# A change to a kernel

A Trainium2 kernel in Tile for eight cores. Each change is traced through the code before it is run; then its result is given, and at the end why.

## The inputs

From the reference program:

~~~python
kernel_name = 'mk_hybrid_d1_jaxref_r4_d2869d'
~~~

The reference program's inputs, by name, type and shape, before any split over the cores:

~~~text
L0_attn_a_x: bfloat16 [2, 1024, 512]
L0_attn_a_w_in: bfloat16 [2560, 512]
L0_attn_a_w_out: bfloat16 [512, 512]
L0_attn_b_Wq1: bfloat16 [512, 512]
L0_attn_b_Wq2: bfloat16 [512, 512]
L0_attn_b_Wk: bfloat16 [512, 512]
L0_attn_b_Wv: bfloat16 [512, 512]
L0_attn_b_Wlam: bfloat16 [512, 16]
L0_attn_b_Wo: bfloat16 [512, 512]
L0_ffn_w_gate_up: bfloat16 [4096, 512]
L0_ffn_w_proj: bfloat16 [512, 2048]
~~~

## The kernel

This version passes the check below. Parts that the changes do not touch are left out, as marked.

~~~python
import numpy as np
from concourse import mybir
import concourse.bass as bass
AF = mybir.ActivationFunctionType
ALU = mybir.AluOpType
AX = mybir.AxisListType
BF = mybir.dt.bfloat16
F32 = mybir.dt.float32
F16 = mybir.dt.float16
I32 = mybir.dt.int32
GROUPS = [list(range(8))]
RMS_EPS = 1.1920928955078125e-07
LN_EPS = 1e-5
NEG = -1.0e30
SCALE = 1.0 / float(np.sqrt(32.0))
def input_shard_spec():
    return {
        "L0_attn_a_x": ("core_a", ("core_b", "hbm"), None),
        "L0_attn_a_w_out": (("core_a", "core_b", "hbm"), None),
        "L0_ffn_w_gate_up": (("core_a", "core_b", "hbm"), None),
        "L0_ffn_w_proj": (None, ("core_a", "core_b", "hbm")),
    }
def bc(ap, shape):
    return ap.to_broadcast(shape)
class K:
    pass
def zipped(*gens):
    gens = list(gens)
    while gens:
        for g in list(gens):
            if next(g, 1) is not None:
                gens.remove(g)
RSQ = 64.0 / 9.0
def rsqrt(k, x, y, t, w):
    vec = k.nc.vector
    vec.tensor_scalar(y.bitcast(I32), x.bitcast(I32), -0.5, float(0x5F3759DF), ALU.mult, ALU.add)
    yield
    if x.shape[-1] == 1:
        vec.tensor_scalar(t, y, y, x, ALU.mult, ALU.mult)
        yield
        vec.scalar_tensor_tensor(w, t, -10.0 / 3.0, t, ALU.add, ALU.mult)
        yield
        vec.scalar_tensor_tensor(y, w, 5.0, y, ALU.add, ALU.mult)
        yield
        return
    vec.tensor_mul(t, y, y)
    yield
    vec.tensor_mul(t, t, x)
    yield
    vec.tensor_scalar(w, t, 0.375, -1.25, ALU.mult, ALU.add)
    yield
    vec.tensor_mul(w, w, t)
    yield
    vec.scalar_tensor_tensor(y, w, 1.875, y, ALU.add, ALU.mult)
    yield
def layernorm(k, pool, src, xn, name):
    vec = k.nc.vector
    st = pool.tile([128, 6], F32, name=name + "_st")
    mv = pool.tile([128, 2], F32, name=name + "_mv")
    s = pool.tile([128, 4], F32, name=name + "_s")
    vec.bn_stats(st[:], src)
    yield
    vec.bn_aggr(mv[:], st[:])
    yield
    vec.tensor_scalar(s[:, 0:1], mv[:, 1:2], LN_EPS, RSQ, ALU.add, ALU.mult)
    yield
    yield from rsqrt(k, s[:, 0:1], s[:, 1:2], s[:, 2:3], s[:, 3:4])
    vec.tensor_scalar(xn, src, mv[:, 0:1], s[:, 1:2], ALU.subtract, ALU.mult)
    yield
def transpose_tokens(k, psp, xn, dst, copy, name):
    nc = k.nc
    tp = psp.tile([128, 4, 128], F16, name=name + "_tp", tag="tp")
    for c in range(4):
        nc.tensor.transpose(tp[:, c, :], xn[:, c * 128:(c + 1) * 128], k.identh[:])
    copy(dst, tp[:])
class Quant:
    def __init__(self, k, pool, w, ng, name):
        self.k, self.w, self.ng = k, w, ng
        self.s = pool.tile([128, ng], F32, name=name + "_s")
        self.sc = pool.tile([128, ng], BF, name=name + "_sc")
        self.thr = pool.tile([128, ng], F32, name=name + "_thr")
        self.A = pool.tile([128, ng, 64], BF, name=name + "_A")
        self.T = pool.tile([128, ng, 64], BF, name=name + "_T")
        self.S = pool.tile([128, ng, 64], BF, name=name + "_S")
    def scales(self):
        self.k.nc.vector.tensor_reduce(self.s[:], self.w, axis=AX.X, op=ALU.add, apply_absolute_value=True)
        yield
        yield from self.thresholds()
    def scales_scalar(self):
        for g in range(self.ng):
            self.k.nc.scalar.activation(self.A[:, g, :], self.w[:, g, :], AF.Abs, accum_out=self.s[:, g:g + 1])
    def thresholds(self):
        vec = self.k.nc.vector
        vec.tensor_scalar(self.sc[:], self.s[:], 1.0 / 64.0, 1e-8, ALU.mult, ALU.max)
        yield
        vec.tensor_single_scalar(self.thr[:], self.sc[:], 0.501953125, ALU.mult)
        yield
        vec.tensor_single_scalar(self.thr[:].bitcast(I32), self.thr[:].bitcast(I32), -65536, ALU.bitwise_and)
        yield
    def spread(self):
        pool = self.k.nc.gpsimd
        pool.tensor_copy(self.T[:], bc(self.thr[:].unsqueeze(2), [128, self.ng, 64]))
        pool.tensor_copy(self.S[:], bc(self.sc[:].unsqueeze(2), [128, self.ng, 64]))
    def words(self, ap):
        return ap.rearrange("p g f -> p (g f)").bitcast(I32)
    def magnitude(self):
        self.k.nc.vector.tensor_single_scalar(self.words(self.A[:]), self.words(self.w), 0x7FFF7FFF, ALU.bitwise_and)
    def compare(self):
        self.k.nc.vector.tensor_tensor(self.T[:], self.A[:], self.T[:], ALU.is_gt)
    def scale(self, eng):
        eng.tensor_mul(self.T[:], self.T[:], self.S[:])
    def sign(self):
        self.k.nc.vector.scalar_tensor_tensor(self.words(self.T[:]), self.words(self.w), -2147450880, self.words(self.T[:]), ALU.bitwise_and, ALU.bitwise_or)
def warm(k, psp, n):
    ps = psp.tile([128, 512], F32, name="warm_ps", tag="mm")
    for _ in range(n):
        k.nc.tensor.matmul(ps[:], k.ident[:], bc(k.zeros[:].unsqueeze(1), [128, 4, 128]), start=True, stop=True)
class FFN:
    def __init__(self, k, pool):
        self.k, self.pool, self.pend = k, pool, []
        self.xt = [pool.tile([128, 4, 128], F16, name=f"f_xt{t}") for t in range(2)]
        self.h = [[pool.tile([128, 2, 128], BF, name=f"f_h{i}_{t}") for t in range(2)] for i in range(8)]
        self.hs = [[pool.tile([128, 2, 128], BF, name=f"f_hs{i}_{t}") for t in range(2)] for i in range(8)]
        self.ms = pool.tile([128, 2, 4], F32, name="f_ms")
        self.tiles = [(i, 4 * (i % 4) + 2 * (i // 4) + hb, hb) for i in range(8) for hb in range(2)]
    def transpose(self, psp, xn, t, copy):
        transpose_tokens(self.k, psp, xn, self.xt[t][:], copy, f"f{t}")
    def square(self, keep=0):
        while len(self.pend) > keep:
            i, t = self.pend.pop(0)
            self.k.nc.scalar.activation(self.hs[i][t][:], self.h[i][t][:], AF.Square)
    def hidden(self, psp, i, t):
        self.activate(i, t, self.multiply(psp, i, t))
    def multiply(self, psp, i, t):
        k, nc = self.k, self.k.nc
        j, R = i // 4, i % 4
        ps = psp.tile([128, 4, 128], F32, name="f_gu", tag="mm")
        for gu in range(2):
            for hb in range(2):
                for c in range(4):
                    nc.tensor.matmul(ps[:, 2 * gu + hb, :], k.wg[j][:, R + 4 * gu, c, hb * 128:(hb + 1) * 128], self.xt[t][:, c, :], start=(c == 0), stop=(c == 3))
        return ps
    def activate(self, i, t, ps):
        nc = self.k.nc
        th = self.pool.tile([128, 2, 128], BF, name="f_th", bufs=3)
        sg = self.pool.tile([128, 2, 128], BF, name="f_sg", bufs=3)
        nc.scalar.activation(th[:], ps[:, 0:2], AF.Tanh, scale=0.5)
        self.square(1)
        nc.vector.scalar_tensor_tensor(sg[:], th[:], 1.0, ps[:, 0:2], ALU.add, ALU.mult)
        nc.vector.tensor_mul(self.h[i][t][:], sg[:], ps[:, 2:4])
        self.pend.append((i, t))
    def project(self, psp, t, finish, split=False, mid=None, sums=3):
        for n, _ in enumerate(self.project_steps(psp, t, finish, split, sums)):
            if n == 3 and mid:
                mid()
    def project_steps(self, psp, t, finish, split=False, sums=3):
        k, nc, ms = self.k, self.k.nc, self.ms[:, t]
        po = psp.tile([128, 512], F32, name="f_po", tag="mm")
        def part(c0, c1, n0, n1):
            for n, (i, w, hb) in list(enumerate(self.tiles))[n0:n1]:
                nc.tensor.matmul(po[:, c0:c1], self.h[i][t][:, hb, :], k.wp[:, w // 2, (w % 2) * 512 + c0:(w % 2) * 512 + c1], start=(n == 0), stop=(n == 15))
        for n in range(4):
            if n == sums:
                self.square()
                pss = psp.tile([128, 1], F32, name="f_ss", tag="tp")
                for m, (i, w, hb) in enumerate(self.tiles):
                    nc.tensor.matmul(pss[:], self.hs[i][t][:, hb, :], k.onesc[:], start=(m == 0), stop=(m == 15))
                nc.vector.tensor_scalar(ms[:, 0:1], pss[:], RSQ / 2048.0, RSQ * 4.0 * RMS_EPS, ALU.mult, ALU.add)
                zipped(rsqrt(k, ms[:, 0:1], ms[:, 1:2], ms[:, 2:3], ms[:, 3:4]))
                yield
            if n < 3:
                part(0, 256 if split else 512, 4 * n, 4 * n + 4)
                yield
        if split:
            part(0, 256, 12, 16)
            finish(po, ms[:, 1:2], 0, 256)
            po = psp.tile([128, 512], F32, name="f_po", tag="st")
# ... lines 178 to 182 left out
SHIFT_FIRST, SHIFT = 0.0, 40.0
LIFT = (SHIFT - SHIFT_FIRST) / SCALE
def attention_units():
    def piece(kt, pq, off):
        r0 = (kt + 1 - pq) // 2
        return (kt, r0, off, (4 - r0) * 128)
    def expand(us, b, pq):
        return [(b, pq, pr, [piece(kt, pq, off) for kt, off in u]) for u in us for pr in range(2)]
    early = [[(0, 0)], [(2, 0), (6, 384)]]
    late = {0: [[(1, 0), (5, 384)], [(4, 0), (3, 256)]], 1: [[(0, 0)], [(1, 0)], [(2, 0), (6, 384)], [(3, 0), (7, 384)], [(4, 0), (5, 256)]]}
    first = [expand(us, b, 0) for us, b in ((early, 0), (early, 1), (late[0], 0), (late[0], 1))]
    second = [[u for u in expand(late[1], b, 1) if u[2] == pr] for b in range(2) for pr in range(2)]
    return sum(first, []), sum(second, [])
class Attention:
    def __init__(self, k, sp, psp, q_r, k_r, km, v_r, y_s, bufs):
# ... lines 198 to 204 left out
        self.rall = sp.tile([128, 2, 2, 2, 4, 2], F32, name="rall")
        self.bad = sp.tile([128, 2, 32], BF, name="bad")
        self.flag = sp.tile([1, 2], I32, name="flag")
# ... lines 208 to 213 left out
    def scores(self, u):
# ... lines 215 to 220 left out
        s = self.st[u] = self.psp.tile([128, 2, 512], F32, name="st", tag="st", bufs=3)
# ... lines 222 to 234 left out
    def probs(self, u):
        nc, k = self.k.nc, self.k
        b, pq, pr, pieces = self.units[u]
        s, n = self.st.pop(u), sum(x[3] for x in pieces)
        p = self.P[u] = self.bufs.pop(0)
        nc.scalar.activation(p[:, :, 0:n], s[:, :, 0:n], AF.Exp, scale=SCALE, bias=k.nshift[:])
        if u < self.plain and pieces[0][0]:
            for kt, r0, off, m in pieces:
                d = p[:, :, off:off + 128]
                nc.gpsimd.affine_select(out=d, in_=d, pattern=[[0, 2], [1, 128]], compare_op=ALU.is_ge, fill=0.0, base=0, channel_multiplier=-1)
    def values(self, last, count):
        nc = self.k.nc
        while self.todo and self.todo[0] <= last and count:
# ... lines 248 to 252 left out
            if start:
                self.acc[g] = self.psp.tile([128, 4, 2, 33], F32, name="acc", tag="mm" if pr and not pq else "acc", bufs=1)
# ... lines 255 to 268 left out
    def combine(self, b, pq, pr):
        vec, sp, a = self.k.nc.vector, self.sp, self.acc[b, pq, pr]
        ra = self.rall[:, pq, b, pr]
        vec.reciprocal(ra, a[:, :, :, 32])
        y = sp.tile([128, 4, 2, 32], F32, name=f"yp{pr}", tag=f"yp{pr}", bufs=2)
# ... lines 274 to 277 left out
        r = sp.tile([128, 4, 2], F32, name="r", tag="r", bufs=2)
# ... lines 279 to 281 left out
    def done(self, pq):
        return not any(self.units[u][1] == pq for u in self.todo)
    def check(self, pq):
        vec = self.k.nc.vector
        rv = self.rall[:, pq].rearrange("p b q r i -> p (b q r i)")
        vec.tensor_single_scalar(self.bad[:, 0], rv, 1e32, ALU.is_gt)
        vec.scalar_tensor_tensor(self.bad[:, 1], rv, 1e-35, self.bad[:, 0], ALU.is_lt, ALU.add)
    def count(self, pq, pf):
        k = self.k
        k.nc.tensor.matmul(pf, k.onesc[:], self.bad[:, 1], start=True, stop=True)
        k.nc.vector.tensor_reduce(self.flag[:, pq:pq + 1], pf, axis=AX.X, op=ALU.max)
def attention_true_max(k, tc, sp, big, wq, wk, score_tiles, pt, acc, q_r, k_r, v_r, y, pq):
    nc = k.nc
    qb, kb = wk[:, 0:1024].bitcast(F16), wk[:, 1024:2048].bitcast(F16)
    ss, mask = wq[:, 0:2048].bitcast(F32), wk[:, 2048:3072]
    vb = sp.tile([128, 4, 132], BF, name="vb")
    lb = sp.tile([128, 4, 2], BF, name="lb")
    yb = sp.tile([128, 4, 64], BF, name="yb")
# ... lines 300 to 302 left out
    with tc.For_i(0, 2, name="batch") as b:
        nc.vector.tensor_copy(qb.rearrange("p (r f) -> p r f", r=4), q_r[:, bass.ds(b * 4, 4), :])
        nc.vector.tensor_copy(kb.rearrange("p (r f) -> p r f", r=4), k_r[:, bass.ds(b * 4, 4), :])
        nc.vector.tensor_copy(vb[:], v_r[:, bass.ds(b * 4, 4), 0:132])
        nc.vector.tensor_copy(lb[:], v_r[:, bass.ds(b * 4, 4), 132 + 2 * pq:134 + 2 * pq])
        with tc.For_i(0, 4, name="tile") as t:
            qt = sp.tile([128, 128], F16, name="qt")
            nc.vector.tensor_copy(qt[:], qb[:, bass.ds(t * 256 + pq * 128, 128)])
            nc.vector.tensor_copy(mask, wide[:, bass.ds(896 - pq * 128 - t * 256, 1024)])
            nm = sp.tile([128, 1], F32, name="nm")
            for j in range(4):
                for hf in range(2):
                    cols = slice(hf * 512, hf * 512 + 512)
                    nc.tensor.matmul(score_tiles[hf], qt[32 * j:32 * j + 32, :], kb[32 * j:32 * j + 32, cols], start=True, stop=True, tile_position=(32 * j, 0))
                    nc.vector.tensor_add(ss[:, cols], score_tiles[hf], mask[:, cols])
                nc.vector.tensor_reduce(nm[:], ss, axis=AX.X, op=ALU.max, negate=True)
                nc.vector.tensor_single_scalar(nm[:], nm[:], SCALE, ALU.mult)
                nc.scalar.activation(p, ss, AF.Exp, scale=SCALE, bias=nm[:])
                for kt in range(8):
                    nc.tensor.transpose(pt[:, kt * 128:kt * 128 + 128], p[:, kt * 128:kt * 128 + 128], k.ident[:])
                nc.scalar.copy(ps, pt)
                for kt in range(8):
                    c = (2 * (kt % 2) + j // 2) * 33
                    nc.tensor.matmul(acc[:, j, :], ps[:, kt * 128:kt * 128 + 128], vb[:, kt // 2, c:c + 33], start=(kt == 0), stop=(kt == 7))
            r = sp.tile([128, 4], F32, name="r")
            nc.vector.reciprocal(r[:], acc[:, :, 32])
            nc.vector.tensor_mul(r[:, 2:4].unsqueeze(1), r[:, 2:4].unsqueeze(1), lb[:, bass.ds(t, 1), :])
            yn = sp.tile([128, 4, 32], F32, name="yn")
            nc.vector.tensor_mul(yn[:], acc[:, :, 0:32], bc(r[:].unsqueeze(2), [128, 4, 32]))
            yt = sp.tile([128, 64], BF, name="yt")
            nc.vector.tensor_sub(yt[:], yn[:, 0:2].rearrange("p a f -> p (a f)"), yn[:, 2:4].rearrange("p a f -> p (a f)"))
            nc.vector.tensor_copy(yb[:, bass.ds(t, 1), :], yt[:].unsqueeze(1))
        nc.vector.tensor_copy(y[:, bass.ds(b * 4, 4), :], yb[:])
def kernel(tc, ins, outs):
    nc = tc.nc
# ... lines 338 to 341 left out
    pid = nc.partition_id()
    vec, act, pool, pe = nc.vector, nc.scalar, nc.gpsimd, nc.tensor
    with tc.sbuf_pool(name="const", bufs=1) as cp:
        ident = cp.tile([128, 128], BF, name="ident")
        identh = cp.tile([128, 128], F16, name="identh")
        ones = cp.tile([128, 128], BF, name="ones")
        zeros = cp.tile([128, 128], BF, name="zeros")
        half = cp.tile([128, 1], F32, name="half")
        nshift = cp.tile([128, 1], F32, name="nshift")
        lift = cp.tile([128, 2, 128], BF, name="lift")
        k.onesc = cp.tile([128, 1], BF, name="onesc")
        selw = cp.tile([128, 28], BF, name="selw")
        selT = cp.tile([16, 512], BF, name="selT")
        k.ident, k.identh, k.zeros, k.nshift, k.lift = ident, identh, zeros, nshift, lift
        k.wg = [cp.tile([128, 8, 4, 256], BF, name=f"wg{j}") for j in range(2)]
        k.wp = cp.tile([128, 8, 1024], BF, name="wp")
        x2 = [cp.tile([128, 512], F32, name=f"x2_{t}") for t in range(2)]
        x3 = [cp.tile([128, 512], F32, name=f"x3_{t}") for t in range(2)]
        wpr = cp.tile([128, 4, 256], BF, name="wpr")
        Qp = Quant(k, cp, wpr[:].rearrange("p c (g f) -> p (c g) f", f=64), 16, "qp")
        wqn = cp.tile([128, 2, 4, 512], BF, name="wqn")
        wkn = cp.tile([128, 4, 512], BF, name="wkn")
        pT = cp.tile([128, 2, 512], BF, name="pT")
        xt0 = [cp.tile([128, 512], BF, name=f"xt0_{t}") for t in range(2)]
        fp = cp
        if True:
            sched = tc.manual_schedule()
# ... lines 369 to 373 left out
            class PS:
                @staticmethod
                def tile(shape, dt, name, tag):
                    return psp.tile(shape, dt, name=name, tag=tag, bufs=2 if tag == "tp" else 6)
            wir = {y: sp.tile([64, 512], BF, name=f"wir{y}") for y in (3,)}
            wirr = sp.tile([64, 5, 512], BF, name="wirr")
            wor = sp.tile([64, 512], BF, name="wor")
            wgr = cp.tile([128, 4, 512], BF, name="wgr")
            order = (3, 1, 2, 0, 4, 5)
            winS = {y: sp.tile([128, 4, 64], BF, name=f"winS{y}") for y in order}
            winG = {y: sp.tile([128, 8, 4, 64], BF, name=f"winG{y}") for y in order}
            def fl(t):
                return t[:].rearrange("p c f -> p (c f)")
# ... lines 387 to 395 left out
            first = sp.tile([128, 1], F32, name="first")
            act.activation(first[:], k.onesc[:], AF.Exp)
            pool.memset(ones[:], 1.0)
            pool.affine_select(out=ident[:], in_=ones[:], pattern=[[-1, 128]], compare_op=ALU.is_equal, fill=0.0, base=0, channel_multiplier=1)
# ... lines 400 to 402 left out
            pool.memset(zeros[:], 0.0)
            d1 = [sp.tile([128, 8, 64], F32, name=f"d1_{i}") for i in range(2)]
            pool.affine_select(out=selw[:], in_=ones[:, 0:28], pattern=[[-32, 28]], compare_op=ALU.is_ge, fill=0.0, base=12 * 32, channel_multiplier=1)
            pool.affine_select(out=selw[:], in_=selw[:], pattern=[[32, 28]], compare_op=ALU.is_ge, fill=0.0, base=31 - 12 * 32, channel_multiplier=-1)
            pool.memset(selT[:], 1.0)
            pool.affine_select(out=selT[:], in_=selT[:], pattern=[[1, 512]], compare_op=ALU.is_ge, fill=0.0, base=0, channel_multiplier=-32)
            pool.affine_select(out=selT[:], in_=selT[:], pattern=[[-1, 512]], compare_op=ALU.is_ge, fill=0.0, base=31, channel_multiplier=32)
            cw = tc.collective(replica_groups=GROUPS, shared_outs=[winG[y][:] for y in order], sems=6, stream="w")
            cc_ = cw.__enter__()
            def send(y):
                n_ = order.index(y)
                src = wor[:] if y == 5 else wir[3][:] if y == 3 else wirr[:, y, :]
                tp = PS.tile([128, 4, 64], BF, name="wtp", tag="tp")
                for kk in range(4):
                    pe.transpose(tp[:, kk, :], src[:, kk * 128:(kk + 1) * 128], ident[0:64, 0:64])
                act.copy(winS[y][:], tp[:])
                inc = cc_.remote_dma_broadcast_einops(winG[y][:].rearrange("p r c f -> p r (c f)"), winS[y][:].rearrange("p c f -> p (c f)"), remote_sem=cc_.sems[n_], repeat="R p f -> S p R f")
                cc_.wait_inc(cc_.sems[n_], inc, acquire=[winG[y][:]])
            warm(k, PS, 4)
            send(3)
            warm(k, PS, 3)
            send(1)
            send(2)
            warm(k, PS, 7)
            xn = [sp.tile([128, 512], F16, name=f"l0_xn{t}") for t in range(2)]
            xnT = sp.tile([128, 4, 256], F16, name="l0_xt")
            zipped(*[layernorm(k, sp, xt0[t][:], xn[t][:], f"l0_{t}") for t in range(2)])
            transpose_tokens(k, PS, xn[0], xnT[:, :, 0:128], act.copy, "l0a")
            transpose_tokens(k, PS, xn[1], xnT[:, :, 128:256], vec.tensor_copy, "l0b")
            def proj(y):
                ph = []
                for hf in range(2):
                    ps = PS.tile([128, 2, 256], F32, name=f"pj{y}", tag="mm")
                    ph.append(ps)
                    for c in range(2):
                        for kk in range(4):
                            for h in range(2):
                                pe.matmul(ps[64 * h:64 * h + 64, c, :], winG[y][:, 2 * (2 * hf + c) + h, kk, :], xnT[:, kk, :], start=(kk == 0), stop=(kk == 3), tile_position=(0, 64 * h))
                return ph
            Qg = [Quant(k, (sp, cp)[j], wgr[:, 2 * j:2 * j + 2].rearrange("p c (g f) -> p (c g) f", f=64), 16, f"qg{j}") for j in range(2)]
            pa = proj(3)
            zipped(Qg[0].scales())
            Qg[0].spread()
            def fill0():
                Qg[0].magnitude()
                yield
                Qg[1].magnitude()
                yield
                Qg[0].compare()
                yield
            zipped(Qg[1].scales(), fill0())
            for d in d1:
                pool.memset(d[:], 0.0)
            def halves(shape, dt, name):
                return [sp.tile(shape, dt, name=f"{name}{i}") for i in range(2)]
            a = halves([128, 8, 64], F32, "a")
            pre = halves([128, 8, 64], F32, "pre")
            wgt = halves([128, 512], F32, "wgt")
            L = halves([128, 8, 64], F32, "L")
            kt = halves([128, 512], BF, "kt")
            v = halves([128, 512], BF, "v")
            for i in range(2):
                act.activation(fl(a[i]), fl(pa[i]), AF.Tanh, scale=0.5, bias=1.0)
                act.activation(fl(a[i]), fl(a[i]), AF.Identity, scale=0.5, bias=half[:])
            for y in (0, 4, 5):
                send(y)
            cw.__exit__(None, None, None)
            Qg[0].scale(pool)
            Qg[1].spread()
            pk = proj(1)
            for i in range(2):
                act.activation(kt[i][:], fl(pk[i]), AF.Tanh)
            pv = proj(2)
            for i in range(2):
                act.copy(v[i][:], fl(pv[i]))
            act.dma_start(out=wpr[:], in_=ins["L0_ffn_w_proj"].rearrange("(c p) d -> p c d", p=128))
            act.dma_start(out=wkn[:], in_=ins["L0_attn_b_Wk"].rearrange("(c p) d -> p c d", p=128))
            for i in range(2):
                vec.tensor_scalar(fl(a[i]), fl(a[i]), 0.6, 0.9995, ALU.max, ALU.min)
                vec.tensor_copy(d1[i][:, :, 0:1], a[i][:, :, 0:1])
                vec.memset(a[i][:, :, 0:1], 0.0)
                vec.tensor_tensor_scan(fl(pre[i]), fl(a[i]), fl(d1[i]), 0.0, ALU.mult, ALU.add)
                vec.tensor_scalar(wgt[i][:], fl(pre[i]), 1e6, 1.0, ALU.mult, ALU.min)
            cs = sp.tile([128, 32], F32, name="cs")
            pq = proj(0)
            q = halves([128, 2, 256], BF, "q")
            qs = halves([128, 2, 256], BF, "qs")
            for i in range(2):
                act.activation(qs[i][:], pq[i][:], AF.Square)
                act.copy(q[i][:], pq[i][:])
            pg = proj(4)
            pm = PS.tile([128, 2, 16], F32, name="pm", tag="tp")
            for tt in range(2):
                for c in range(4):
                    pe.matmul(pm[:, tt, :], qs[c // 2][:, c % 2, tt * 128:(tt + 1) * 128], selw[:, 12 - 4 * c:28 - 4 * c], start=(c == 0), stop=(c == 3))
            mq = sp.tile([128, 32], F32, name="mq")
            rq = halves([128, 32], F32, "rq")
            rw = sp.tile([128, 32], F32, name="rw")
            rqb = sp.tile([128, 32], BF, name="rqb")
            def state(i):
                vec.tensor_mul(kt[i][:], kt[i][:], v[i][:])
                yield
                vec.tensor_mul(wgt[i][:], kt[i][:], wgt[i][:])
                yield
                vec.tensor_tensor_scan(fl(L[i]), fl(a[i]), wgt[i][:], 0.0, ALU.mult, ALU.add)
                yield
                vec.tensor_copy(cs[:, 8 * i:8 * i + 8], pre[i][:, :, 63])
                vec.tensor_copy(cs[:, 16 + 8 * i:24 + 8 * i], L[i][:, :, 63])
                yield
            def rms():
                vec.tensor_scalar(mq[:], pm[:].rearrange("p t h -> p (t h)"), 1.0 / 32.0, RMS_EPS, ALU.mult, ALU.add)
                yield
                yield from rsqrt(k, mq[:], rq[0][:], rq[1][:], rw[:])
                vec.tensor_copy(rqb[:], rq[0][:])
                yield
            zipped(state(0))
            zipped(state(1))
            ev = sp.tile([128, 8, 32], F32, name="ev")
            ce = tc.collective(replica_groups=GROUPS, shared_outs=[ev[:]], sems=1, stream="c")
# ... lines 522 to 528 left out
            for i in range(2):
                act.activation(g1[i][:], fl(pg[i]), AF.Tanh, scale=0.5)
                act.activation(gg[i][:], g1[i][:], AF.Identity, scale=0.5, bias=half[:])
            for i in range(2):
                act.activation(gn[i][:], g1[i][:], AF.Identity, scale=-0.5, bias=half[:])
            gv = halves([128, 2, 256], BF, "gv")
            qg = halves([128, 512], BF, "qg")
            dP = sp.tile([128, 4, 33], F32, name="dP")
            dL = sp.tile([128, 4, 33], F32, name="dL")
            E = sp.tile([128, 4, 33], F32, name="E")
            evv = ev[:].rearrange("p r (z c h) -> p z c r h", z=2, c=4)
            cin = sp.tile([128, 4, 4], F32, name="cin")
            for d in (dP, dL):
                pool.memset(d[:, :, 0:1], 0.0)
            def fill1():
                Qg[0].sign()
                yield
                for i in range(2):
# ... lines 547 to 559 left out
                yield
            zipped(rms(), fill1())
            cf = tc.collective(replica_groups=GROUPS, shared_outs=[k.wg[0][:], k.wg[1][:]], sems=2, stream="f")
            cc_ = cf.__enter__()
            gT = [cp.tile([128, 4, 256], BF, name=f"gT{j}") for j in range(2)]
            def gather(j, between=None):
                qv = Qg[j].T[:].rearrange("p (c g) f -> p c (g f)", c=2)
                tp = PS.tile([128, 4, 256], BF, name="gtp", tag="tp")
                for cc in range(2):
                    for kk in range(4):
                        pe.transpose(tp[:, kk, cc * 128:(cc + 1) * 128], qv[:, cc, kk * 128:(kk + 1) * 128], ident[:])
                if between:
                    between()
                act.copy(gT[j][:], tp[:])
                inc = cc_.remote_dma_broadcast_einops(k.wg[j][:].rearrange("p r c f -> p r (c f)"), gT[j][:].rearrange("p c f -> p (c f)"), remote_sem=cc_.sems[j], repeat="R p f -> S p R f")
                cc_.wait_inc(cc_.sems[j], inc, acquire=[k.wg[j][:]])
            M = halves([128, 8, 64], F32, "M")
            qm = halves([128, 512], BF, "qm")
            y1 = halves([128, 2, 256], BF, "y1")
            for i in (1, 0):
                (pool if i else vec).tensor_mul(M[i][:], pre[i][:], bc(cin[:, 2 * i:2 * i + 2].rearrange("p c h -> p (c h)").unsqueeze(2), [128, 8, 64]))
            for i, n in enumerate(("L0_attn_b_Wq1", "L0_attn_b_Wq2")):
                act.dma_start(out=wqn[:, i], in_=ins[n].rearrange("(c p) d -> p c d", p=128))
            rqT = sp.tile([16, 256], BF, name="rqT")
            prt = PS.tile([16, 256], BF, name="prt", tag="tp")
            pb = [PS.tile([128, 2, 256], F32, name=f"pb{i}", tag="mm") for i in range(2)]
            def spread_rms():
                warm(k, PS, 3)
                for tt in range(2):
                    pe.transpose(prt[:, tt * 128:(tt + 1) * 128], rqb[:, tt * 16:(tt + 1) * 16], ident[:])
                act.copy(rqT[:], prt[:])
            warm(k, PS, 4)
            gather(0, spread_rms)
            warm(k, PS, 2)
            for c in range(4):
                pe.matmul(pb[c // 2][:, c % 2, :], selT[:, c * 128:(c + 1) * 128], rqT[:], start=True, stop=True)
            po = [PS.tile([128, 512], F32, name=f"po1_{t}", tag="mm") for t in range(2)]
            def outproj(y, start, stop, tts=(0, 1), cs=range(4)):
                for tt in tts:
                    for c in cs:
                        pe.matmul(po[tt][:], y(c, tt), winG[5][:, :, c, :], start=(start and c == 0), stop=(stop and c == 3))
            outproj(lambda c, tt: gv[c // 2][:, c % 2, tt * 128:(tt + 1) * 128], True, False)
            for i in range(2):
                vec.tensor_add(fl(M[i]), fl(M[i]), fl(L[i]))
                vec.tensor_mul(qm[i][:], qg[i][:], fl(M[i]))
                vec.tensor_mul(fl(y1[i]), qm[i][:], fl(pb[i]))
                for tt in range(2):
                    outproj(lambda c, tt: y1[i][:, c % 2, tt * 128:(tt + 1) * 128], False, i == 1, (tt,), (2 * i, 2 * i + 1))
            Qg[1].compare()
            Qg[1].scale(pool)
            def pre1(tt):
                if tt == 1:
                    Qg[1].sign()
                vec.tensor_add(x2[tt][:], po[tt][:], xt0[tt][:])
                return x2[tt]
            Qp.scales_scalar()
            f_xn = [fp.tile([128, 512], F16, name=f"f_xn{t}") for t in range(2)]
            zipped(layernorm(k, fp, pre1(0)[:], f_xn[0][:], "f_ln0"), Qp.thresholds())
            Qp.spread()
            zipped(layernorm(k, fp, pre1(1)[:], f_xn[1][:], "f_ln1"))
            s1.__exit__(None, None, None)
            att = tc.sbuf_pool(name="att", bufs=1)
            ap = att.__enter__()
            wq = ap.tile([128, 4, 8, 128], BF, name="wq")
            wk = ap.tile([128, 4, 8, 4, 32], BF, name="wk")
            q_s = [ap.tile([128, 8, 128], F16, name=f"q_s{t}") for t in range(2)]
            k_s = [ap.tile([128, 8, 128], F16, name=f"k_s{t}") for t in range(2)]
            v_s = ap.tile([128, 8, 136], BF, name="v_s")
            q_r = ap.tile([128, 8, 256], F16, name="q_r")
            k_r = ap.tile([128, 8, 256], F16, name="k_r")
            km = ap.tile([128, 4, 8, 256], F16, name="km")
            v_r = ap.tile([128, 8, 136], BF, name="v_r")
            y_s = [ap.tile([128, 8, 64], BF, name=f"y_s{t}") for t in range(2)]
            y_r = [ap.tile([128, 8, 64], BF, name=f"y_r{t}") for t in range(2)]
            wv = ap.tile([128, 4, 512], BF, name="wv")
            wo = ap.tile([128, 4, 512], BF, name="wo")
            wl = ap.tile([128, 4, 16], BF, name="wl")
            mark = ap.tile([1, 16], BF, name="mark")
            def load_weights():
                nc.sync.dma_start(out=wv[:], in_=ins["L0_attn_b_Wv"].rearrange("(c p) d -> p c d", p=128))
                nc.sync.dma_start(out=wl[:], in_=ins["L0_attn_b_Wlam"].rearrange("(c p) d -> p c d", p=128))
                nc.sync.dma_start(out=wo[:], in_=ins["L0_attn_b_Wo"].rearrange("(c p) d -> p c d", p=128))
                pool.memset(v_s[:, :, 0:132].rearrange("p s (a f) -> p s a f", f=33)[:, :, :, 32:33], 1.0)
            def gather_b():
                gather(1)
                cf.__exit__(None, None, None)
            def quant_b():
                Qp.compare()
                for i in range(4):
                    pool.tensor_copy(wk[:, :, :, i, :], wkn[:, :, (i // 2) * 256:(i // 2) * 256 + 256].rearrange("p c (s f) -> p c s f", s=8))
            def quant_c():
                Qp.scale(vec)
                Qp.sign()
            def quant_d():
                qpv = Qp.T[:].rearrange("p (c g) f -> p c (g f)", c=4)
                tp = PS.tile([128, 2, 512], BF, name="ptp", tag="tp")
                for hb in range(2):
                    for c in range(4):
                        pe.transpose(tp[:, hb, c * 128:(c + 1) * 128], qpv[:, c, hb * 128:(hb + 1) * 128], ident[:])
                act.copy(pT[:], tp[:])
                cm = tc.collective(replica_groups=GROUPS, shared_outs=[k.wp[:]], sems=1, stream="f")
                cc_ = cm.__enter__()
                inc = cc_.remote_dma_broadcast_einops(k.wp[:], pT[:].rearrange("p c f -> p (c f)"), remote_sem=cc_.sems[0], repeat="R p f -> S p R f")
                cc_.wait_inc(cc_.sems[0], inc, acquire=[k.wp[:]])
                cm.__exit__(None, None, None)
                for i in range(2):
                    pool.tensor_copy(wq[:, :, :, i * 64:(i + 1) * 64], wqn[:, i].rearrange("p c (s f) -> p c s f", s=8))
                nc.sync.dma_start(out=mark[:], in_=pT[0:1, 0, 0:16])
                load_weights()
                pool.memset(lift[:, 0], LIFT)
                pool.memset(lift[:, 1], 0.0)
                pool.affine_select(out=lift[:], in_=lift[:], pattern=[[0, 2], [1, 128]], compare_op=ALU.is_ge, fill=-1e30, base=0, channel_multiplier=-1)
                for h in range(4):
                    pool.memset(km[:, h].rearrange("p r f -> p (r f)").bitcast(F32), 0.0)
            xn2 = [fp.tile([128, 512], F16, name=f"l2_xn{t}") for t in range(2)]
            xb = [fp.tile([128, 4, 128], F16, name=f"l2_xt{t}") for t in range(2)]
            def finish1(tt):
                def finish(po, r, c0, c1):
                    vec.scalar_tensor_tensor(x3[tt][:], po[:], r, x2[tt][:], ALU.mult, ALU.add)
                    zipped(layernorm(k, fp, x3[tt][:], xn2[tt][:], f"l2_{tt}"))
                return finish
            f1 = FFN(k, ap)
            warm(k, PS, 8)
            f1.transpose(PS, f_xn[0], 0, act.copy)
            gather_b()
            hooks = {(0, 0): quant_b, (1, 0): quant_c, (2, 0): lambda: f1.transpose(PS, f_xn[1], 1, act.copy), (3, 0): quant_d}
            for i, t in [(i + j, t) for j in (0, 4) for t in range(2) for i in range(4)][:13]:
                f1.hidden(PS, i, t)
                if (i, t) in hooks:
                    hooks[i, t]()
            f1.project(PS, 0, finish1(0), sums=1)
            for i in (5, 6, 7):
                f1.hidden(PS, i, 1)
            project1 = f1.project_steps(PS, 1, finish1(1))
            next(project1)
            next(project1)
            v_sv = v_s[:, :, 0:132].rearrange("p s (t h f) -> p s t h f", t=2, h=2)
            v_sl = v_s[:, :, 132:136].rearrange("p s (t h) -> p s t h", t=2)
            tl = fp.tile([128, 2, 16], F32, name="tl")
            ca = tc.collective(replica_groups=GROUPS, shared_outs=[q_r[:], k_r[:], v_r[:]], sems=5, stream="a")
            cc_ = ca.__enter__()
            wkv = wk[:].rearrange("p c s a f -> p c s (a f)")
            s3 = tc.sbuf_pool(name="s3", bufs=1)
            sp = s3.__enter__()
            class PS2:
                @staticmethod
                def tile(shape, dt, name, tag="mm"):
                    return psp2.tile(shape, dt, name=name, tag=tag if tag == "acc" else "mm", bufs=1)
            class PS3:
                @staticmethod
                def tile(shape, dt, name, tag):
                    return psp2.tile([128, 4, 512], dt, name=name, tag="st", bufs=3)[:, :, 0:128]
            def two(t):
                return t[:].rearrange("p (i g) f -> p i (g f)", i=2)
            early = [wqn[:, i, 2 * j:2 * j + 2] for i in range(2) for j in range(2)] + [w[:, 2 * j:2 * j + 2] for w in (wkn, wgr) for j in range(2)]
            early += [two(t) for t in (Qp.A, Qp.S, Qg[1].A, Qg[1].S, Qp.T, Qg[1].T, gT[0], gT[1], wpr)] + [pT[:]]
            def project_qk(tt, w, s, hf, tag="mm"):
                ps = (PS2 if tt else PS).tile([128, 4, 128], F32, name="pqk", tag=tag)
                for i in range(4):
                    for c in range(4):
                        pe.matmul(ps[:, i, :], w[:, c, hf * 4 + i, :], xb[tt][:, c, :], start=(c == 0), stop=(c == 3))
                (act.copy if tt == 0 else vec.tensor_copy)(s[tt][:, hf * 4:hf * 4 + 4, :], ps[:])
            def exchange(n_, tt, s, d):
                inc = cc_.remote_dma_broadcast_einops(d[:, :, tt * 128:(tt + 1) * 128], s[tt][:], remote_sem=cc_.sems[2 * n_ + tt], rearrange="R p S f -> S p R f")
                cc_.wait_inc(cc_.sems[2 * n_ + tt], inc, acquire=[d[:, :, tt * 128:(tt + 1) * 128]])
            def spread_keys(tt, h, copy):
                rows, cols = slice(32 * h, 32 * h + 32), slice(tt * 128, tt * 128 + 128)
                copy(km[rows, h, :, cols], k_r[rows, :, cols])
            def project_v(tt):
                pl = PS2.tile([128, 16], F32, name="pl", tag="mm")
                for c in range(4):
                    pe.matmul(pl[:], xb[tt][:, c, :], wl[:, c, :], start=(c == 0), stop=(c == 3))
                pv = PS2.tile([128, 512], F32, name="pv2", tag="acc")
                for c in range(4):
                    pe.matmul(pv[:], xb[tt][:, c, :], wv[:, c, :], start=(c == 0), stop=(c == 3))
                yield
                act.activation(tl[:, tt, :], pl[:], AF.Tanh, scale=0.5)
                for hf in range(2):
                    vec.tensor_copy(v_sv[:, :, tt, hf, 0:32], pv[:, hf * 256:hf * 256 + 256].rearrange("p (s f) -> p s f", s=8))
                vec.tensor_scalar(v_sl[:, :, tt, :], tl[:, tt, :].rearrange("p (s h) -> p s h", s=8), 0.5, 0.5, ALU.mult, ALU.add)
            transpose_tokens(k, PS, xn2[0], xb[0][:], act.copy, "l20")
            next(project1)
            f1.square()
            for n_, (w, s, d) in enumerate(((wkv, k_s, k_r), (wq[:], q_s, q_r))):
                for hf in range(2):
# ... lines 745 to 748 left out
            for h in range(4):
                spread_keys(0, h, pool.tensor_copy)
            zipped(project1)
            warm(k, PS, 4)
            p1.__exit__(None, None, None)
# ... lines 754 to 764 left out
            at.probs(2)
            zipped(v0)
            at.scores(4)
            project_qk(1, wkv, k_s, 0, "mm")
# ... lines 769 to 781 left out
            at.probs(7)
            zipped(v1)
            inc = cc_.remote_dma_broadcast_einops(v_r[:], v_s[:], remote_sem=cc_.sems[4], rearrange="R p S f -> S p R f")
            cc_.wait_inc(cc_.sems[4], inc, acquire=[v_r[:]])
# ... lines 786 to 796 left out
            for h in range(4):
                spread_keys(1, h, (vec, pool)[h // 2].tensor_copy)
            f2 = f1
            x5 = [sp.tile([128, 512], BF, name=f"x5_{t}") for t in range(2)]
            yT2 = [sp.tile([128, 4, 128], BF, name=f"yT2_{t}") for t in range(2)]
            po3 = {}
            def correct(tt, score_tiles, pt, acc):
                sched.__exit__(None, None, None)
                nbad = nc.values_load(at.flag[0:1, tt:tt + 1], min_val=0, max_val=128)
                with tc.If(nbad > 0):
                    with tc.sbuf_pool(name=f"s3b{tt}", bufs=1) as sp2:
                        attention_true_max(k, tc, sp2, wqn[:].rearrange("p a c f -> p (a c f)"), wq[:].rearrange("p c s f -> p (c s f)"), wk[:].rearrange("p c s a f -> p (c s a f)"), score_tiles(), pt(), acc(), q_r, k_r, v_r, y_s[tt], tt)
                return tc.manual_schedule()
            def send_y(tt):
                with tc.collective(replica_groups=GROUPS, shared_outs=[y_r[tt][:]], sems=1, stream="a") as cc_:
                    inc = cc_.remote_dma_broadcast_einops(y_r[tt][:], y_s[tt][:], remote_sem=cc_.sems[0], rearrange="R p S f -> S p R f")
                    cc_.wait_inc(cc_.sems[0], inc, acquire=[y_r[tt][:]])
            def turn_y(psp, tt, copy):
                yf = y_r[tt][:].rearrange("p r f -> p (r f)")
                tp = psp.tile([128, 4, 128], BF, name="ytp", tag="tp")
                for c in range(4):
                    pe.transpose(tp[:, c, :], yf[:, c * 128:(c + 1) * 128], ident[:])
                copy(yT2[tt][:], tp[:])
            def outproj_y(psp, tt):
                po = psp.tile([128, 512], F32, name="po3", tag="mm")
                for c in range(4):
                    pe.matmul(po[:], yT2[tt][:, c, :], wo[:, c, :], start=(c == 0), stop=(c == 3))
                    if c == 1:
                        yield
                vec.tensor_add(x2[tt][:], po[:], x3[tt][:])
                yield
                for n, _ in enumerate(layernorm(k, fp, x2[tt][:], f_xn[tt][:], f"f_ln{tt}")):
                    if n in (0, 3, 7):
                        yield
            N, H = len(at.units), at.half
            step = None
            for u in range(11, N):
# ... lines 834 to 838 left out
                if late == 4:
                    free = psp2.tile([128, 2, 512], F32, name="st", tag="st", bufs=3)
                    sched = correct(0, lambda: [free[:, 0], free[:, 0]], lambda: PS2.tile([128, 1024], BF, name="fpt", tag="mm")[:], lambda: free[:, 1, 0:132].rearrange("p (j f) -> p j f", j=4))
# ... lines 842 to 844 left out
                if late == 2:
                    at.count(0, PS2.tile([1, 32], F32, name="pf", tag="mm")[:])
# ... lines 847 to 853 left out
                if late == 14:
                    f2.transpose(PS2, f_xn[0], 0, vec.tensor_copy)
            class PS:
                @staticmethod
                def tile(shape, dt, name, tag):
                    if name == "f_gu" or tag == "st":
                        t = psp2.tile([128, 2, 512], F32, name=name, tag="st", bufs=3)[:, 0]
                        return t.rearrange("p (a b) -> p a b", a=shape[1]) if len(shape) == 3 else t
                    return psp2.tile(shape, dt, name=name, tag="mm" if tag == "tp" else "acc", bufs=1)
# ... lines 863 to 869 left out
            at.count(1, PS2.tile([1, 32], F32, name="pf", tag="mm")[:])
# ... lines 871 to 873 left out
            free = psp2.tile([128, 2, 512], F32, name="st", tag="st", bufs=3)
            sched = correct(1, lambda: [free[:, 0], free[:, 0]], lambda: PS2.tile([128, 1024], BF, name="fpt", tag="mm")[:], lambda: free[:, 1, 0:132].rearrange("p (j f) -> p j f", j=4))
# ... lines 876 to 878 left out
            for i in range(4, 8):
                f2.hidden(PS, i, 0)
                if i == 5:
                    turn_y(PS, 1, act.copy)
                if i == 6:
                    rest = outproj_y(PS, 1)
                    next(rest)
                    next(rest)
            zipped(rest)
            pieces = ((0, 0, 512), (1, 0, 256), (1, 256, 512))
            wk_ = wk[:].rearrange("p c s a f -> p (c s a f)")
# ... lines 890 to 894 left out
            def finish2(tt):
                def finish(po, r, c0, c1):
                    n_ = pieces.index((tt, c0, c1))
                    vec.scalar_tensor_tensor(x5[tt][:, c0:c1], po[:, c0:c1], r, x2[tt][:, c0:c1], ALU.mult, ALU.add)
                    inc = cc_.remote_dma_broadcast_einops(every[n_], x5[tt][:, c0:c1], remote_sem=cc_.sems[n_], repeat="R p f -> S p R f")
                    cc_.wait_inc(cc_.sems[n_], inc, acquire=[every[n_]])
                return finish
            f2.project(PS, 0, finish2(0), mid=lambda: f2.transpose(PS, f_xn[1], 1, act.copy))
            for i in range(8):
                f2.hidden(PS, i, 1)
# ... lines 905 to 913 left out
~~~

## The check

Each version is built for the chip and then run in the instruction-level simulator with its race detector on. The run must end, and the outputs must be finite and agree with the reference within bounds. A version can fail by a data race, a semaphore race, a deadlock, NaN or inf, wrong values, a read of memory that it has not written, or a refusal by the build. The simulator fills memory that was never written with NaN and refuses most reads of bytes that still belong to an earlier tile. Tile gives a tile its slot at its first write; tiles of one tag take their slots in the order in which the code first writes them, while other ready work may be reordered; a deadlock over slots is found when the kernel is built.

## Change 1, to the kernel above

~~~diff
--- before.py
+++ after.py
@@ -105,8 +105,8 @@
         return ap.rearrange("p g f -> p (g f)").bitcast(I32)
     def magnitude(self):
         self.k.nc.vector.tensor_single_scalar(self.words(self.A[:]), self.words(self.w), 0x7FFF7FFF, ALU.bitwise_and)
-    def compare(self):
-        self.k.nc.vector.tensor_tensor(self.T[:], self.A[:], self.T[:], ALU.is_gt)
+    def compare(self, eng):
+        eng.tensor_tensor(self.T[:], self.A[:], self.T[:], ALU.is_gt)
     def scale(self, eng):
         eng.tensor_mul(self.T[:], self.T[:], self.S[:])
     def sign(self):
@@ -448,7 +448,7 @@
                 yield
                 Qg[1].magnitude()
                 yield
-                Qg[0].compare()
+                Qg[0].compare(vec)
                 yield
             zipped(Qg[1].scales(), fill0())
             for d in d1:
@@ -605,7 +605,7 @@
                 vec.tensor_mul(fl(y1[i]), qm[i][:], fl(pb[i]))
                 for tt in range(2):
                     outproj(lambda c, tt: y1[i][:, c % 2, tt * 128:(tt + 1) * 128], False, i == 1, (tt,), (2 * i, 2 * i + 1))
-            Qg[1].compare()
+            Qg[1].compare(vec)
             Qg[1].scale(pool)
             def pre1(tt):
                 if tt == 1:
@@ -616,6 +616,7 @@
             f_xn = [fp.tile([128, 512], F16, name=f"f_xn{t}") for t in range(2)]
             zipped(layernorm(k, fp, pre1(0)[:], f_xn[0][:], "f_ln0"), Qp.thresholds())
             Qp.spread()
+            Qp.compare(pool)
             zipped(layernorm(k, fp, pre1(1)[:], f_xn[1][:], "f_ln1"))
             s1.__exit__(None, None, None)
             att = tc.sbuf_pool(name="att", bufs=1)
@@ -644,11 +645,10 @@
                 gather(1)
                 cf.__exit__(None, None, None)
             def quant_b():
-                Qp.compare()
+                Qp.scale(pool)
                 for i in range(4):
                     pool.tensor_copy(wk[:, :, :, i, :], wkn[:, :, (i // 2) * 256:(i // 2) * 256 + 256].rearrange("p c (s f) -> p c s f", s=8))
             def quant_c():
-                Qp.scale(vec)
                 Qp.sign()
             def quant_d():
                 qpv = Qp.T[:].rearrange("p (c g) f -> p c (g f)", c=4)
@@ -682,7 +682,8 @@
             warm(k, PS, 8)
             f1.transpose(PS, f_xn[0], 0, act.copy)
             gather_b()
-            hooks = {(0, 0): quant_b, (1, 0): quant_c, (2, 0): lambda: f1.transpose(PS, f_xn[1], 1, act.copy), (3, 0): quant_d}
+            quant_b()
+            hooks = {(1, 0): quant_c, (2, 0): lambda: f1.transpose(PS, f_xn[1], 1, act.copy), (3, 0): quant_d}
             for i, t in [(i + j, t) for j in (0, 4) for t in range(2) for i in range(4)][:13]:
                 f1.hidden(PS, i, t)
                 if (i, t) in hooks:
~~~

### Trace

1. The diff, hunk by hunk.
 - `compare(self, eng)`: the `is_gt` over `A` and `T` takes its engine as an argument. Buffers `[128, ng, 64]` BF.
 - `fill0`: `Qg[0].compare(vec)`; same engine as before.
 - After the out-projection: `Qg[1].compare(vec)`; same engine.
 - After `Qp.spread()`: new `Qp.compare(pool)`, reading `Qp.A`, reading and writing `Qp.T`.
 - `quant_b`: `Qp.compare()` goes, `Qp.scale(pool)` comes in front of the four `wk` copies. `quant_c`: `Qp.scale(vec)` goes, `Qp.sign()` stays.
 - The call of `quant_b` moves from hook `(0, 0)` to directly after `gather_b()`. No PSUM tag, collective, semaphore number or tile shape changes.

2. Signature. Does any caller still use the old form? Three objects exist: `Qg[0]`, `Qg[1]`, `Qp`. The printed calls are `Qg[0].compare(vec)`, `Qg[1].compare(vec)` and `Qp.compare(pool)`. `vec` and `pool` are bound at `vec, act, pool, pe = nc.vector, nc.scalar, nc.gpsimd, nc.tensor`, ahead of all uses. `fill1` is partly left out; its printed part calls `Qg[0].sign()`, so the compare of `Qg[0]` has come earlier, in `fill0`. All printed callers pass an engine.

3. Who writes `Qp.A` before the moved compare? `Qp` never runs `magnitude`; `Qp.scales_scalar()` writes it with `activation(self.A[:, g, :], self.w[:, g, :], AF.Abs, accum_out=...)` for g = 0, 1, ..., 15. That fills all 16 groups of 64, 1024 elements per partition. The call stands before the zipped `layernorm(...)` and `Qp.thresholds()`, hence before the compare. It reads `wpr`, loaded by `act.dma_start(out=wpr[:], ...)` much earlier. ScalarE to GpSimd is a cross-engine read after write; Tile records it on the tile and adds the wait, also where the order is fixed by hand, since no printed line turns dependency tracking off.

4. Who writes `Qp.T`? `spread` does, on `pool`: `pool.tensor_copy(self.T[:], bc(self.thr[:]...))`, then the copy into `S`. The compare follows on the same engine. The Trainium skill's GPSIMD page warns that consecutive Pool instructions do not hold the eight cores together, and that a read of partitions another core wrote needs a wait. Here every operand starts at partition 0 and spans 128, so core k handles 16k..16k+15 in both the copy and the compare. The copy reads per-partition thresholds, and no data crosses partitions. Tile also sees the write-read pair on `T`. So no stale byte can arise there.

5. Operand legality of `pool.tensor_tensor(T, A, T, is_gt)`. All three are BF tiles in SBUF from `cp`; none is in PSUM, which GpSimd cannot reach. Elementwise work with two inputs is described for GpSimd, only slower. The open question is the ALU op: does the engine accept `is_gt` in a `tensor_tensor`? The kernel already runs `pool.affine_select` with `is_ge` and `is_equal`, but that is another instruction. The Trainium skill does not say that comparison is barred from GpSimd, nor list the accepted ops. This remains a residual risk of a build refusal, without a line that shows one.

6. Exact values. The compare gives 1.0 or 0.0 in BF on either engine; the inputs are BF and are compared exactly in fp32. `T` is output and second input with an identical access pattern, so each element is read before its own position is written, as in the VectorE form. `Qp.scale(pool)` multiplies 0 or 1 by a BF scale, exact as well. `sign` then ORs the sign bits of `wpr` into the words of `T`. The order compare, scale, sign is kept: compare after `spread`, scale in `quant_b`, sign in `quant_c`. The result is bit for bit what it was.

7. `quant_b` before the hidden loop. First trip: `gather_b()`, then `Qp.scale(pool)` and four copies into `wk[:, :, :, i, :]` from `wkn` for i = 0..3, columns 0:256 for i = 0, 1 and 256:512 for i = 2, 3. Then `hidden(0,0)` without a hook, `hidden(1,0)` followed by `quant_c`, `(2,0)` the transpose, `(3,0)` `quant_d`. The loop's last trip, number 13, is `(4, 1)`, with no hook, as before. `wk` is made by `ap.tile` and `wkn` loaded by DMA, both earlier. `wk`'s first reader is `project_qk`, later still.

8. Can the earlier `wk` write form a wait cycle? `wk` lives in `att`, opened after `s1.__exit__`, so its bytes may wait for readers of `s1` tiles. The printed `s1` uses all precede that exit. The pool queue is now spread, compare, `gather_b`'s part if any runs there, scale, copies. The compare waits only for ScalarE's Abs and `spread`'s own inputs. Scale waits for the compare and `S`. None needs a later FFN instruction, so nothing in front of the copies looks forward.
 VectorE's `Qp.sign()` waits for pool's scale, which does not wait for `sign`. `gather_b` needs `Qg[1].sign()`, issued inside `pre1(1)`; that VectorE op depends on `Qg[1].scale(pool)`, queued ahead of `Qp.spread()`. The chain runs one way and closes without a cycle.

9. Lost waits. Taking compare and scale off VectorE removes VectorE's implicit place between hidden and sign. Is `sign` still ordered after the product? It reads and writes `T` last written by `pool.tensor_mul`, so a cross-engine wait arises from the access history. `quant_d`'s transposes read `T` after `sign`, unchanged. Later reuse of `Qp.A`, `Qp.S` and `Qp.T` through `early` writes the same tile objects, so their writers order after the GpSimd readers. The shared port between VectorE and GpSimd costs time, not order.

10. Slots and space. No tile is added and no tag gains an allocation. Moving `wk`'s first write ahead of `f_th`, `f_sg` and `f_gu` changes nothing within a tag, as `wk` has its own name in a pool with `bufs=1`. PSUM order is as before since `quant_b` allocates none.

11. Weighing. The riskiest new access is the GpSimd compare on `Qp.T`; its inputs are closed by `scales_scalar` and `spread`, its reader by the tracked dependency into `Qp.scale(pool)`. What is left is acceptance of `is_gt` on that engine, possible but unsupported by any line. The forecast is a pass, with a build refusal as the main alternative.

Verdict before the run: it passes the check (chance of passing: 73 in 100).

### Result

The version was refused by the build.

~~~text
AssertionError: tensor_tensor on nc.gpsimd: is_gt with in0 dt.bfloat16, in1 dt.bfloat16 and out dt.bfloat16 has no Pool-engine datapath: with a floating-point out the Pool engine runs only pow, or add, subtract and mult on floating-point inputs (neuron-cc: NCC_IBIR766 "the Pool engine only supports pow/add/subtract/mult for float TensorTensor", or NCC_IXCG966 / NCC_IXCG083 when in0 is a 32- or 64-bit integer); use nc.vector.tensor_tensor
~~~

## Trying a fix

The message refuses a `tensor_tensor` on `nc.gpsimd` whose op is `is_gt` and whose in0, in1 and out are all bfloat16: with a floating-point out, Pool runs only pow, add, subtract and mult. Step 5 left that question open. The line that sets it off is the new `Qp.compare(pool)`, which passes `pool` as `eng` into `eng.tensor_tensor(self.T[:], self.A[:], self.T[:], ALU.is_gt)`; `A` and `T` are BF tiles. The other two calls, `Qg[0].compare(vec)` and `Qg[1].compare(vec)`, stay on VectorE. `Qp.scale(pool)` is a bfloat16 mult, which the message allows and `Qg[0].scale(pool)` already used. The repair can supply an engine that has this comparison in `tensor_tensor`. The message names `nc.vector`; changing only the argument keeps the early compare, the scale on Pool and the moved `quant_b`.

~~~diff
--- before.py
+++ after.py
@@ -617,5 +617,5 @@
             zipped(layernorm(k, fp, pre1(0)[:], f_xn[0][:], "f_ln0"), Qp.thresholds())
             Qp.spread()
-            Qp.compare(pool)
+            Qp.compare(vec)
             zipped(layernorm(k, fp, pre1(1)[:], f_xn[1][:], "f_ln1"))
             s1.__exit__(None, None, None)
~~~

A pass is expected. VectorE ran this same comparison in the passing kernel. At its new place it waits for `Qp.spread()` on Pool, which needs only `Qp.thresholds()` and the earlier `Qg[1].scale(pool)`, so no cycle forms with `Qg[1].sign()` behind it. `Qp.scale(pool)` then waits for the compare, and `Qp.sign()` for the scale. No tile or slot is added. The remaining risk is the earlier `wk` copies over bytes of `s1`, which tracked releases should order. Chance of passing: 90 in 100.

The patched version passed the check.

The pass confirms that the engine of this one compare was the whole fault the check met; the patched version was not run on a chip. The patch cures the fault and adds no wait beyond those the data needs. It gives up the compare on Pool. The early compare, `Qp.scale(pool)` and the moved `quant_b` stay and passed together, none tested alone. With the patch, no printed call sends a comparing `tensor_tensor` to Pool.

## Why change 1 failed

The deciding rule comes from the message: with a floating-point output, `tensor_tensor` on GpSimd runs only pow, or add, subtract and mult on floating-point inputs. A comparison is outside that list, whatever the order or the data, and a multiply of bfloat16 tiles is inside it. In the passing kernel the compare was protected by its engine: `compare` was written with `self.k.nc.vector`, so no caller could choose another.

On a chip. The build refuses this version, so no program exists and nothing reaches a chip.

The trace in hindsight. Step 5 went wrong. It asked the right question, "does the engine accept `is_gt` in a `tensor_tensor`?", then let it stand as a "residual risk of a build refusal, without a line that shows one". The lack of a printed prohibition was counted as leave to proceed. The printed kernel gave a hint though not the rule: `compare` was bound to `nc.vector`, while `scale` already took `eng` and was called with `pool`; the visible comparisons on `pool` were `affine_select`, another instruction. Among the printed lines, the change was the first to put a comparing `tensor_tensor` on GpSimd.

Step 6's "on either engine" assumed that same legality and is false for GpSimd. What steps 4, 8 and 9 say of the order around the compare on Pool decides nothing for this version, which cannot be built. The account of `Qp.scale(pool)` and `Qp.sign()` in steps 8 and 9 still applies to the patched version, whose pass agrees with it.

Step 11 named a build refusal as the main alternative, yet the chance given was 73.

To carry over. When a change moves a `tensor_tensor` to GpSimd, check its ALU operation together with its dtypes: with a floating-point output only pow, or add, subtract and mult on floating-point inputs, are accepted, so a bfloat16 `is_gt` is refused although the multiply beside it is legal.
